# A change to a kernel

A Trainium2 kernel in raw Bass. Each change is traced through the code before it is run; then its result is given, and at the end why.

## The inputs

From the reference program:

~~~python
kernel_name = 'mk_adj_resnorm_d1_adj_r2_7becdf'
_drawn_inputs = setup_inputs
def setup_inputs(seed: int=0):
    np.random.seed(seed)
    _w = jnp.asarray
    def _rec_inputs():
        import jax
        import jax.numpy as jnp
        _gk = jax.random.key(seed)
        x = -0.0002928 + 1 * jax.random.normal(jax.random.fold_in(_gk, 1), (64, 128, 256), jnp.float32)
        _a = jax.random.bernoulli(jax.random.fold_in(_gk, 2), 0.125, (64, 128, 128))
        _a = jnp.logical_or(_a, jnp.swapaxes(_a, -1, -2))
        _a = jnp.logical_or(_a, jnp.eye(128, dtype=bool))
        adj = _a.astype(jnp.int32)
        return (x, adj)
    x, adj = _rec_inputs()
    def _L0_gnn_setup():
        import jax, jax.numpy as jnp
        import numpy as np
        L = 3
        D = 256
        B, N = (8, 512)
        EPS = 1e-05
        def layernorm(x, gamma, beta):
            mu = jnp.mean(x, axis=-1, keepdims=True)
            var = jnp.var(x, axis=-1, keepdims=True)
            return (x - mu) * jax.lax.rsqrt(var + EPS) * gamma + beta
        key = jax.random.key(seed)
        ks = jax.random.split(key, 12)
        s = 1.0 / np.sqrt(D)
        node_features = jax.random.normal(ks[0], (B, N, D), dtype=jnp.float32)
        adjacency_matrix = jax.random.randint(ks[1], (B, N, N), 0, 2, dtype=jnp.int32)
        return {'node_features': node_features, 'adjacency_matrix': adjacency_matrix, 'attn_w': jax.random.normal(ks[2], (L, 2 * D), dtype=jnp.float32) * (1.0 / np.sqrt(2 * D)), 'attn_b': jax.random.normal(ks[3], (L,), dtype=jnp.float32) * 0.01, 'W1': jax.random.normal(ks[4], (L, D, 4 * D), dtype=jnp.float32) * s, 'b1': jnp.zeros((L, 4 * D), dtype=jnp.float32), 'W2': jax.random.normal(ks[5], (L, 4 * D, D), dtype=jnp.float32) * (1.0 / np.sqrt(4 * D)), 'b2': jnp.zeros((L, D), dtype=jnp.float32), 'g1': jnp.ones((L, D), dtype=jnp.float32), 'beta1': jnp.zeros((L, D), dtype=jnp.float32), 'g2': jnp.ones((L, D), dtype=jnp.float32), 'beta2': jnp.zeros((L, D), dtype=jnp.float32)}
    _L0_gnn_all = _L0_gnn_setup()
    _L0_gnn_in = {k: v for k, v in _L0_gnn_all.items() if k in ('attn_w', 'attn_b', 'W1', 'b1', 'W2', 'b2', 'g1', 'beta1', 'g2', 'beta2')}
    del _L0_gnn_all
    return {'x': x, 'adj': adj, 'L0_gnn_attn_w': _L0_gnn_in['attn_w'], 'L0_gnn_attn_b': _L0_gnn_in['attn_b'], 'L0_gnn_W1': _L0_gnn_in['W1'], 'L0_gnn_b1': _L0_gnn_in['b1'], 'L0_gnn_W2': _L0_gnn_in['W2'], 'L0_gnn_b2': _L0_gnn_in['b2'], 'L0_gnn_g1': _L0_gnn_in['g1'], 'L0_gnn_beta1': _L0_gnn_in['beta1'], 'L0_gnn_g2': _L0_gnn_in['g2'], 'L0_gnn_beta2': _L0_gnn_in['beta2']}
def setup_inputs(seed=0):
    import zlib
    import numpy as np
    out = dict(_drawn_inputs(seed))
    spreads = {'L0_gnn_b1': (0.0, 0.1),
     'L0_gnn_b2': (0.0, 0.1),
     'L0_gnn_g1': (1.0, 0.2),
     'L0_gnn_beta1': (0.0, 0.1),
     'L0_gnn_g2': (1.0, 0.2),
     'L0_gnn_beta2': (0.0, 0.1)}
    factors = {'L0_gnn_attn_b': 64.0}
    for name, (base, spread) in spreads.items():
        noise = np.random.default_rng([zlib.crc32(name.encode()), seed]).standard_normal(out[name].shape)
        drawn = base * np.exp(spread * noise) if base else spread * noise
        out[name] = jnp.asarray(drawn.astype(out[name].dtype))
    for name, factor in factors.items():
        out[name] = (out[name] * factor).astype(out[name].dtype)
    return out
~~~

## The kernel

This version passes the check below. Parts that the changes do not touch are left out, as marked.

~~~python
from contextlib import ExitStack
import concourse.bass as bass
from concourse import mybir
ALU = mybir.AluOpType
ACT = mybir.ActivationFunctionType
F32 = mybir.dt.float32
F32R = mybir.dt.float32r
I32 = mybir.dt.int32
AX_X = mybir.AxisListType.X
P = 128
EPS = 1e-5
MASKED = 1e30
SLOPE = 0.2
def gnn_layers_resnorm_kernel(nc, x, adj, attn_w, attn_b, W1, b1, W2, b2, g1, beta1, g2, beta2, y_dram):
    B, N, D = x.shape
    L, _, F = W1.shape
    G = 4
    NG = B // G
    U = L * NG
# ... lines 20 to 23 left out
    Q = 32
    C = P // Q
    assert N == P and T == 512 and NG == 16 and KD == 2 and KF == 8
    with ExitStack() as ctx:
# ... lines 28 to 41 left out
        w1_parts = nc.dram_tensor("w1_parts", [L - 1, 2, KD * F // T, P, T], F32, kind="Internal").ap()
        w2_parts = nc.dram_tensor("w2_parts", [L - 1, 2, KF * D // T, P, T], F32, kind="Internal").ap()
        z_parts = nc.dram_tensor("z_parts", [P, GD], F32, kind="Internal").ap()
# ... lines 45 to 83 left out
        zt_raw = sb("zt_raw", [P, C, G * KD, Q])
# ... lines 85 to 92 left out
        x_input = w2_raw[:, 0:G, :].rearrange("p b d -> p (b d)")
# ... lines 94 to 110 left out
        y_in = sem("y_in")
        stored = sem("stored")
# ... lines 113 to 149 left out
        z1_blocks_done = sem("z1_blocks_done")
        z1_stored = sem("z1_stored")
        zt_in = sem("zt_in")
# ... lines 153 to 156 left out
        ht_lo_done = sem("ht_lo_done")
# ... lines 158 to 167 left out
        x_step = sem("x_step")
# ... lines 169 to 172 left out
        res3_done = sem("res3_done")
# ... lines 174 to 176 left out
        y_done = sem("y_done")
        held = sem("held")
        LAST = (L - 1) * NG
# ... lines 180 to 182 left out
        def group(u):
            return u % NG
        def layer(u):
            return u // NG
        def xg(u):
            return X[:, bass.ds(group(u) * GD, GD)]
        def xb(u, b):
            return X[:, bass.ds(group(u) * GD + b * D, D)]
        def last_b(b):
            return X[:, b * D:(b + 1) * D]
        def row(params, u):
            return params[:, bass.ds(layer(u), 1), :].rearrange("p o d -> p (o d)")
        def rows4(params, u):
            return params[:, bass.ds(layer(u), 1), :].broadcast_to([P, G, D])
        def col(params, u, c):
            return params[:, bass.ds(layer(u), 1), c]
        def flat(tile):
            return tile[:, :, :].rearrange("p a b -> p (a b)")
        def by_quarter(tile):
            return tile[:, :, :].rearrange("p n (a r) -> p n a r", a=C)
        def by_graph(ap):
            return ap.rearrange("p (b d) -> p b d", b=G)
        def need(eng, semaphore, value):
            if not isinstance(value, int) or value > 0:
                eng.wait_ge(semaphore, value)
        def hold(eng, semaphore, value):
            need(eng, semaphore, value)
            if not isinstance(value, int):
                eng.sem_inc(held, 1)
        def run_steps(eng, start, step, finish):
            start()
            step(0, close=False, raw=1, head=True)
            for l in range(L - 1):
                step(l * NG + 1, piece=(l + 1, 1, 0))
                with eng.Fori(1, PIECES) as j:
                    step(l * NG + 1 + j, piece=(l + 1, 1, j))
                with eng.Fori(0, PIECES) as j:
                    step(l * NG + 1 + PIECES + j, piece=(l + 1, 2, j))
                with eng.Fori(1 + 2 * PIECES, NG - 1) as g:
# ... lines 222 to 237 stand in the diff
            eng.tensor_tensor(by_graph(xg(u)), by_graph(xg(u)), rows4(g2_rows, u), ALU.mult).then_inc(x_step, 1)
        def shift_x(eng, u):
            hold(eng, x_step, 2 * u + 2)
            eng.tensor_tensor(by_graph(xg(u)), by_graph(xg(u)), rows4(beta2_rows, u), ALU.add).then_inc(x_step, 1)
        ctx.enter_context(nc.allow_non_contiguous_dma(reason="3072 small parameters go down the partitions, once"))
        block = ctx.enter_context(nc.Block())
        def rows_of(src):
            return src.rearrange("(o l) d -> o l d", o=1).broadcast_to([P, L, src.shape[1]])
        @block.sync
        def _(sp):
# ... lines 248 to 250 left out
            def load_adj(u):
                need(sp, blocked_done, u)
                sp.dma_start(by_graph(adj_in[:, :]),
                             adj[bass.ds(group(u) * G, G), :, :].rearrange("b i j -> i b j")
# ... lines 255 to 263 left out
            def store_piece(l, which, j):
                n = 2 * PIECES * (l - 1) + PIECES * (which - 1) + j
                parts, raw = (w1_parts, w1_raw) if which == 1 else (w2_parts, w2_raw)
                sp.wait_ge(piece_hi_done, n + 1)
                sp.dma_start(parts[l - 1, 0, bass.ds(j, 1), :, :].rearrange("o p f -> p (o f)"), piece_hi[:, :].bitcast(F32)
                             ).then_inc(piece_stored, 16)
                hold(sp, piece_lo_done, n + 1)
                sp.dma_start(parts[l - 1, 1, bass.ds(j, 1), :, :].rearrange("o p f -> p (o f)"),
                             flat(raw)[:, bass.ds(j * T, T)]).then_inc(piece_stored, 16)
# ... lines 273 to 275 left out
                    sp.wait_ge(hid_mm, KF * (l * NG - 1) + (half + 1) * KF // 2)
                    for part, tile in enumerate((w1_hi, w1_lo)):
                        sp.dma_start(tile[:, :, half * T:(half + 1) * T].bitcast(F32),
                                     w1_parts[l - 1, part, :, :, :].rearrange("(k h) p f -> h p k f", k=KD)[half]
                                     ).then_inc(w1_half_in[half], 16)
            def load_w2(l):
                sp.wait_ge(mlp_mm, 2 * l * NG)
                for part, tile in enumerate((w2_hi, w2_lo)):
                    sp.dma_start(flat(tile).rearrange("p (j f) -> p j f", f=T).bitcast(F32),
                                 w2_parts[l - 1, part, :, :, :].rearrange("j p f -> p j f")).then_inc(w2_parts_in, 16)
            def turn_z(u):
                sp.wait_ge(z1_blocks_done, u)
                sp.dma_start(z_parts, res1[:, :]).then_inc(z1_stored, 16)
                hold(sp, z1_stored, 16 * u)
                hold(sp, ht_lo_done, u)
                quarters = z_parts.rearrange("(a s) (c n) -> c s a n", a=C, c=C)
                for c in range(C):
                    sp.dma_start(zt_raw[c * Q:(c + 1) * Q, :, :, :].rearrange("p a n r -> p a (n r)"),
                                 quarters[c]).then_inc(zt_in, 16)
            def spread_sj(u):
                sp.wait_ge(sj_blocks_done, u - 1)
                sp.dma_start(sj_parts, sj_blocks[:, :]).then_inc(sj_stored, 16)
                hold(sp, neg_scores_done, u)
                hold(sp, sj_stored, 16 * (u - 1))
                sp.dma_start(sj_rows[:, :].rearrange("p (a n) -> p a n", a=C),
                             sj_parts.rearrange("(o a s) r -> o a s r", o=1, a=C)[:, :, 0:G, :]
                             .rearrange("o a b r -> o a (b r)").broadcast_to([P, C, G * Q])).then_inc(sj_in, 16)
            def start():
# ... lines 304 to 313 left out
                sp.dma_start(by_graph(adj_second[:, :]), adj[G:2 * G, :, :].rearrange("b i j -> i b j")
                             ).then_inc(adj_second_in, 16)
                load_x(2, 2, x_in[2])
                sp.wait_ge(rows_in, 16 * N_ROWS)
                sp.wait_ge(w2_in, 16)
                sp.wait_ge(adj_landed, 16)
                load_adj(2)
                attn_rows(1, L, x_in[3])
                load_x(4, 4, x_in[3])
                spread_sj(2)
                sp.wait_ge(adj_landed, 32)
# ... lines 325 to 332 stand in the diff
                    load_raw(raw)
                if piece is not None and piece[0] == 1 and piece[1] == 1:
                    j = piece[2]
# ... lines 336 to 359 stand in the diff
                    load_w1_halves(last_of + 1)
                if mix:
# ... lines 362 to 367 stand in the diff
            def finish():
                for i in range(2):
                    graphs = slice(B - G + i * G // 2, B - G + (i + 1) * G // 2)
                    sp.wait_ge(last_y_done[i], G // 2)
                    sp.dma_start(y_dram[graphs, :, :].rearrange("b i d -> i b d"),
                                 by_graph(X[:, 0:GD])[:, i * G // 2:(i + 1) * G // 2, :]).then_inc(stored, 16)
                sp.wait_ge(stored, 16 * (NG + 1))
            run_steps(sp, start, step, finish)
        @block.gpsimd
        def _(pool):
            def offsets(u):
                pool.wait_ge(blocked_done, u + 1)
                hold(pool, neg_si_done, u + 1)
                for b in range(G):
                    pool.tensor_scalar(offset[:, b * N:(b + 1) * N], offset[:, b * N:(b + 1) * N], MASKED,
                                       neg_si[:, b:b + 1], ALU.mult, ALU.add).then_inc(offset_done, 1)
            def split(raw, hi, lo, n, hi_done, lo_done):
                pool.tensor_scalar(hi, raw, 1.0, 0.0, ALU.mult, ALU.add).then_inc(hi_done, 1)
                pool.wait_ge(hi_done, n + 1)
                pool.tensor_tensor(lo, raw, hi.bitcast(F32), ALU.subtract).then_inc(lo_done, 1)
# ... lines 388 to 393 left out
            def split_piece(l, which, j):
                n = 2 * PIECES * (l - 1) + PIECES * (which - 1) + j
                raw, landed = (w1_raw, w1_in) if which == 1 else (w2_raw, w2_in)
                part = flat(raw)[:, bass.ds(j * T, T)]
                pool.wait_ge(landed, 16 * l + 16)
                hold(pool, piece_stored, 32 * n)
                pool.tensor_copy(piece_hi[:, :], part).then_inc(piece_hi_done, 1)
                hold(pool, piece_hi_done, n + 1)
                pool.tensor_tensor(part.bitcast(F32R), part, piece_hi[:, :].bitcast(F32), ALU.subtract
                                   ).then_inc(piece_lo_done, 1)
            def scales(n, first, moments_done, moments, scratch, norm_step, scratch_used):
                var, rstd, nmean, shift = (scratch[:, i, :] for i in range(4))
                pool.wait_ge(moments_done, G * n + G + first)
                hold(pool, scratch_used, G * n + first)
                pool.tensor_scalar(var, moments[:, :, 1], EPS, None, ALU.add).then_inc(norm_step, 1)
# ... lines 409 to 413 left out
            def scales1(u):
                scales(u, 0, moments1_done, moments1, scratch1, norm1_step, z1_done)
            def scales2(u):
                pool.wait_ge(x_step, 2 * u + 1)
                scales(u, 1, moments2_done, moments2, scratch2, norm2_step, z2_done)
            def normalise3(u):
                n = u - LAST
                scales(n, 0, moments3_done, moments3, scratch3, norm3_step, y_done)
                hold(pool, norm3_step, 4 * n + 4)
# ... lines 423 to 428 stand in the diff
                pool.tensor_tensor(last, last, rows4(beta2_rows, U - 1), ALU.add).then_inc(last_input_done, 1)
            def normalise_last(i):
                for b in range(i * G // 2, (i + 1) * G // 2):
                    pool.tensor_scalar(last_b(b), last_b(b), scratch3[:, 1, b:b + 1], scratch3[:, 3, b:b + 1],
                                       ALU.mult, ALU.add).then_inc(last_y_done[i], 1)
            def scale_residual(u):
                hold(pool, z1_done, G * u + G)
                pool.tensor_tensor(by_graph(xg(u)), by_graph(z1[:, :]), rows4(g1_rows, u), ALU.mult
                                   ).then_inc(q_step, 1)
            def shift_residual(u):
                pool.wait_ge(c1_done, 1)
                hold(pool, q_step, 2 * u + 1)
                pool.tensor_tensor(by_graph(xg(u)), by_graph(xg(u)), rows4(c1_rows, u), ALU.add
                                   ).then_inc(q_step, 1)
            def start():
# ... lines 444 to 446 left out
                for i, free in enumerate((z2_done, x_step)):
# ... lines 448 to 452 left out
                                       pattern=[[-1, P]], channel_multiplier=1).then_inc(ident_done, 1)
                pool.wait_ge(norm_const, 1)
                offsets(0)
                split_w1()
                offsets(1)
                scales1(0)
                offsets(2)
                pool.wait_ge(rows_in, 16 * N_ROWS)
# ... lines 461 to 489 stand in the diff
                n = U - 1 - LAST
                scales(n, 0, moments3_done, moments3, scratch3, norm3_step, y_done)
                pool.wait_ge(norm3_step, 4 * n + 4)
                normalise_last(1)
            run_steps(pool, start, step, finish)
        @block.scalar
        def _(act):
            def x_high(u):
                need(act, mix_mm, 2 * u)
                need(act, x_lo_done, u)
                act.activation(x_hi[:, :], xg(u), ACT.Copy).then_inc(x_hi_done, 1)
            def softmax_numerators(u):
                act.wait_ge(neg_max_done, u + 1)
                need(act, pt_mm, u)
                need(act, row_inv_done, u)
# ... lines 505 to 508 left out
            def pt_high(u):
                act.wait_ge(pt_mm, u + 1)
                need(act, mix_mm, 2 * u)
                need(act, pt_done, u)
                act.activation(pt_hi[:, :], ps_scores[:, :], ACT.Copy).then_inc(pt_hi_done, 1)
# ... lines 514 to 517 left out
            def normalise1(u):
                act.wait_ge(norm1_step, 4 * u + 4)
                if isinstance(u, int) and u == 1:
                    act.wait_ge(zt_mm, 1)
                else:
                    need(act, z1_blocks_done, u - 1)
                need(act, q_step, 2 * u - 1)
                normalise((lambda b: z1[:, b * D:(b + 1) * D]), (lambda b: res1[:, b * D:(b + 1) * D]), scratch1,
                          z1_done)
# ... lines 527 to 537 left out
            def h_high(u):
                hold(act, zt_in, 16 * C * u)
                for k in range(KD):
                    part = zt_raw[:, :, :, :].rearrange("p a (b k) r -> p k a b r", k=KD)[:, k]
                    act.activation(part, part, ACT.Identity, bias=col(beta1_cols, u, k), scale=col(g1_cols, u, k)
                                   ).then_inc(ht_step, 1)
                act.wait_ge(hid_mm, KF * u)
                act.wait_ge(ht_lo_done, u)
                hold(act, ht_step, KD * u + KD)
                act.activation(by_quarter(ht_hi), zt_raw[:, :, :, :].rearrange("p a n r -> p n a r"), ACT.Copy
                               ).then_inc(ht_hi_done, 1)
            def gelu(u, c):
                act.wait_ge(hid_mm, KF * u + c + 1)
                if c == 0:
                    need(act, mlp_mm, 2 * u)
# ... lines 553 to 558 left out
            def start():
# ... lines 560 to 577 left out
                softmax_numerators(0)
                pt_high(0)
                act.wait_ge(x_in[1], 16)
                x_high(1)
                normalise1(0)
                softmax_numerators(1)
                act.wait_ge(cols_in, 16 * N_COLS)
                first_h_high()
# ... lines 586 to 593 stand in the diff
                        if head and c == 1:
                            act.wait_ge(x_in[2], 16)
                            x_high(2)
                        if head and c == 4:
# ... lines 598 to 614 stand in the diff
                act.wait_ge(norm3_step, 4 * (U - 1 - LAST) + 4)
                for b in range(G // 2):
                    act.activation(last_b(b), last_b(b), ACT.Identity, bias=scratch3[:, 3, b:b + 1],
                                   scale=scratch3[:, 1, b:b + 1]).then_inc(last_y_done[0], 1)
            run_steps(act, start, step, finish)
        @block.vector
        def _(dve):
            def token_dots(u, part=None, late=0):
                first_units = isinstance(u, int) and u < 4
                if part != 1:
                    dve.wait_ge(x_in[min(u, 2) if first_units else 3], 16 if first_units else 48)
                    need(dve, x_late, 16 * late)
                    need(dve, neg_si_done, u)
                if part != 0:
                    if isinstance(u, int) and u <= 2:
                        need(dve, scores_mm, u)
                    else:
                        dve.wait_ge(sj_blocks_done, u - 2)
                for n in range(G if part == 1 else 0, G if part == 0 else 2 * G):
                    b = n % G
                    weights, dot = (wi_rows, si_raw) if n < G else (wj_rows, neg_sj)
                    need(dve, dots_done, 2 * G * u + n - 1)
# ... lines 637 to 640 left out
                if not (isinstance(u, int) and u < 2):
                    dve.wait_ge(dots_done, 2 * G * u + 2 * G)
                    need(dve, sj_stored, 16 * (u - 2))
                    dve.transpose(sj_blocks[:, :], neg_sj[:, :]).then_inc(sj_blocks_done, 1)
                dve.wait_ge(dots_done, 2 * G * u + G)
                need(dve, offset_done, G * u)
                dve.tensor_scalar(neg_si[:, :], si_raw[:, :], bias_attn[:, bass.ds(layer(u), 1)], None, ALU.subtract
                                  ).then_inc(neg_si_done, 1)
            def compare(u):
                second = isinstance(u, int) and u == 1
                if second:
                    dve.wait_ge(adj_second_in, 16)
                else:
                    dve.wait_ge(adj_landed, 16 if isinstance(u, int) and u == 0 else 16 * u)
                need(dve, neg_scores_done, u)
                dve.tensor_tensor(by_graph(offset[:, :]), by_graph(adj_second[:, :] if second else adj_in[:, :]),
                                  neg_ident[:, :].unsqueeze(1).broadcast_to([P, G, N]), ALU.is_le
                                  ).then_inc(blocked_done, 1)
            def masked_scores(u):
                first = isinstance(u, int) and u < 2
# ... lines 661 to 665 left out
                need(dve, prob_done, G * u)
                if first:
                    dve.tensor_tensor(neg_scores[:, :], ps_scores[:, :], offset[:, :], ALU.add
                                      ).then_inc(neg_scores_done, 1)
                else:
                    dve.tensor_tensor(neg_scores[:, :].rearrange("p (b a r) -> p b a r", b=G, a=C),
                                      sj_rows[:, :].rearrange("p (a b r) -> p b a r", b=G, a=C),
                                      offset[:, :].rearrange("p (b a r) -> p b a r", b=G, a=C), ALU.add
                                      ).then_inc(neg_scores_done, 1)
            def leaky_minimum(u):
# ... lines 676 to 679 left out
                dve.tensor_reduce(neg_max[:, :], by_graph(neg_scores[:, :]), AX_X, ALU.min).then_inc(neg_max_done, 1)
            def invert_sums(u):
                dve.wait_ge(prob_done, G * u + G)
                need(dve, res1_done, G * u)
                dve.reciprocal(row_inv[:, :], row_sum[:, :]).then_inc(row_inv_done, 1)
            def x_low(u):
                dve.wait_ge(x_hi_done, u + 1)
                need(dve, mix_mm, 2 * u)
                dve.tensor_tensor(x_lo[:, :], xg(u), x_hi[:, :].bitcast(F32), ALU.subtract).then_inc(x_lo_done, 1)
            def pt_low(u):
                dve.wait_ge(pt_hi_done, u + 1)
                need(dve, mix_mm, 2 * u)
                dve.tensor_tensor(pt_lo[:, :], ps_scores[:, :], pt_hi[:, :].bitcast(F32), ALU.subtract
                                  ).then_inc(pt_done, 1)
            def add_mix(u, i):
                if i == 0:
                    dve.wait_ge(row_inv_done, u + 1)
                    need(dve, z1_done, G * u)
                    if not (isinstance(u, int) and u < 2):
                        dve.wait_ge(z1_stored, 16 * (u - 1))
                dve.wait_ge(mix_mm, 2 * u + i + 1)
                for b in range(i * G // 2, (i + 1) * G // 2):
                    dve.scalar_tensor_tensor(res1[:, b * D:(b + 1) * D], ps_mix[:, b // 2, (b % 2) * D:(b % 2 + 1) * D],
                                             row_inv[:, b:b + 1], xb(u, b), ALU.mult, ALU.add).then_inc(res1_done, 1)
            def statistics(n, first, src, src_done, per_src, stats, stats_done, moments_done):
                need(dve, moments_done, G * n + first)
                for b in range(G):
                    if b % (G // per_src) == 0:
                        (hold if per_src == 1 else need)(dve, src_done, per_src * n + b // (G // per_src) + 1)
                    dve.bn_stats(stats[:, b, :], src(b)).then_inc(stats_done, 1)
            def aggregate(n, first, stats, stats_done, moments, moments_done, norm_step):
                need(dve, norm_step, 4 * n + first)
                hold(dve, stats_done, G * n + G)
                for b in range(G):
                    dve.bn_aggr(moments[:, b, :], stats[:, b, :]).then_inc(moments_done, 1)
            def statistics1(u):
                statistics(u, 0, (lambda b: res1[:, b * D:(b + 1) * D]), res1_done, G, stats1, stats1_done,
                           moments1_done)
            def aggregate1(u):
                aggregate(u, 0, stats1, stats1_done, moments1, moments1_done, norm1_step)
            def z_blocks(u):
                dve.wait_ge(z1_done, G * u + G)
                dve.transpose(res1[:, :].rearrange("p (c n r) -> p c n r", c=C, n=G * KD),
                              z1[:, :].rearrange("p (n c s) -> p c n s", n=G * KD, c=C)).then_inc(z1_blocks_done, 1)
# ... lines 724 to 729 left out
            def h_low(u):
                dve.wait_ge(ht_hi_done, u + 1)
                dve.wait_ge(hid_mm, KF * u)
                dve.tensor_tensor(by_quarter(ht_lo), zt_raw[:, :, :, :].rearrange("p a n r -> p n a r"),
                                  by_quarter(ht_hi).bitcast(F32), ALU.subtract).then_inc(ht_lo_done, 1)
            def act_low(u, c):
                dve.wait_ge(act_hi_done, KF * u + c + 1)
                if c == 0:
                    need(dve, mlp_mm, 2 * u)
                dve.tensor_tensor(act_lo[:, c, :], ps_hid[c % 3][:, :], act_hi[:, c, :].bitcast(F32), ALU.subtract
                                  ).then_inc(act_lo_done, 1)
            def add_mlp(u):
                dve.wait_ge(q_step, 2 * u + 2)
                dve.wait_ge(z2_done, G * u + 1)
                for i in range(2):
                    dve.wait_ge(mlp_mm, 2 * u + i + 1)
                    dve.tensor_tensor(res2[:, i * T:(i + 1) * T], ps_mlp[:, i, :],
                                      X[:, bass.ds(group(u) * GD + i * T, T)], ALU.add).then_inc(res2_done, 1)
            def statistics2(u):
                statistics(u, 1, (lambda b: res2[:, b * D:(b + 1) * D]), res2_done, 2, stats2, stats2_done,
                           moments2_done)
            def aggregate2(u):
                aggregate(u, 1, stats2, stats2_done, moments2, moments2_done, norm2_step)
            def add_last_input(u):
                dve.wait_ge(norm2_step, 4 * u + 5)
                for b in range(G):
                    dve.scalar_tensor_tensor(res2[:, b * D:(b + 1) * D], res2[:, b * D:(b + 1) * D],
                                             scratch2[:, 2, b:b + 1], row(g2_rows, u), ALU.add, ALU.mult
                                             ).then_inc(last_scaled, 1)
                dve.wait_ge(last_input_done, 1)
                for b in range(G):
                    dve.wait_ge(last_scaled, b + 1)
                    last = dve.scalar_tensor_tensor(last_b(b), res2[:, b * D:(b + 1) * D], scratch2[:, 1, b:b + 1],
                                                    last_b(b), ALU.mult, ALU.add)
                last.then_inc(res3_done, 1)
            def add_input(u):
                n = u - LAST
                dve.wait_ge(x_step, 2 * u + 3)
                dve.wait_ge(y_in, 16 * n + 16)
                need(dve, stored, 16 * n)
                dve.tensor_tensor(y, xg(u), x_input, ALU.add).then_inc(res3_done, 1)
            def statistics3(u, src=lambda b: y[:, b * D:(b + 1) * D]):
                n = u - LAST
                statistics(n, 0, src, res3_done, 1, stats3, stats3_done, moments3_done)
            def aggregate3(u):
                aggregate(u - LAST, 0, stats3, stats3_done, moments3, moments3_done, norm3_step)
            def start():
# ... lines 777 to 785 left out
                x_low(0)
                invert_sums(0)
                pt_low(0)
                token_dots(1)
                compare(1)
                add_mix(0, 0)
                add_mix(0, 1)
                statistics1(0)
                aggregate1(0)
                masked_scores(1)
                leaky_minimum(1)
                token_dots(2)
                compare(2)
                x_low(1)
                first_h_low()
                invert_sums(1)
                pt_low(1)
                masked_scores(2)
# ... lines 804 to 811 stand in the diff
                if close:
                    add_mlp(t - 1)
                low(0)
                if head:
# ... lines 816 to 868 stand in the diff
                aggregate3(U - 1)
            run_steps(dve, start, step, finish)
        @block.tensor
        def _(pe):
            def split_product(dst, products, done=None):
                last = None
                for n, (stationary, moving) in enumerate(products):
                    last = pe.matmul(dst, stationary, moving, start=(n == 0), stop=(n == len(products) - 1))
                if done is not None:
                    last.then_inc(done, 1)
            def spread_scores(u):
                pe.wait_ge(dots_done, 2 * G * u + 2 * G)
                need(pe, pt_done, u)
# ... lines 882 to 885 left out
            def transpose_probs(u):
                pe.wait_ge(prob_done, G * u + G)
                if isinstance(u, int) and u < 2:
# ... lines 889 to 894 left out
            def mix_neighbours(u):
                pe.wait_ge(pt_done, u + 1)
                pe.wait_ge(x_lo_done, u + 1)
                if isinstance(u, int) and u == 1:
                    pe.wait_ge(ht_lo_done, 1)
                else:
                    need(pe, res1_done, G * u)
                for b in range(G):
                    tok, feat = slice(b * N, (b + 1) * N), slice(b * D, (b + 1) * D)
                    split_product(ps_mix[:, b // 2, (b % 2) * D:(b % 2 + 1) * D],
                                  [(pt_hi[:, tok], x_hi[:, feat]), (pt_hi[:, tok], x_lo[:, feat]),
                                   (pt_lo[:, tok], x_hi[:, feat])],
                                  mix_mm if b % 2 else None)
# ... lines 908 to 915 left out
            def first_product(u, c, first_of=None):
# ... lines 917 to 920 left out
                if isinstance(u, int) and u == 0 and c == 0:
                    pe.wait_ge(w1_split, 1)
                if first_of is not None and c % (KF // 2) == 0:
                    pe.wait_ge(w1_half_in[c // (KF // 2)], 32 * first_of)
                if c == 0:
                    pe.wait_ge(ht_hi_done, u + 1)
                need(pe, act_lo_done, KF * u + max(c - 2, 0))
# ... lines 928 to 935 left out
            def second_product(u, b, first_of=None):
                tok = slice(b * N, (b + 1) * N)
                dst = ps_mlp[:, b // 2, (b % 2) * D:(b % 2 + 1) * D]
                if b == 0:
                    if isinstance(u, int) and u == 0:
                        pe.wait_ge(w2_split, 1)
                    if first_of is not None:
                        pe.wait_ge(w2_parts_in, 32 * first_of)
                    need(pe, res2_done, 2 * u)
                for c in range(KF):
                    if b == 0:
                        pe.wait_ge(act_hi_done, KF * u + c + 1)
                    pe.matmul(dst, act_hi[:, c, tok], w2_hi[:, c, :], start=(c == 0), stop=False)
                    pe.matmul(dst, act_hi[:, c, tok], w2_lo[:, c, :], start=False, stop=False)
                for c in range(KF):
                    if b == 0:
                        pe.wait_ge(act_lo_done, KF * u + c + 1)
                    last = pe.matmul(dst, act_lo[:, c, tok], w2_hi[:, c, :], start=False, stop=(c == KF - 1))
                if b % 2:
                    last.then_inc(mlp_mm, 1)
            def start():
                pe.wait_ge(ident_done, 4)
                spread_scores(0)
                transpose_probs(0)
                mix_neighbours(0)
# ... lines 961 to 968 stand in the diff
                        if head and c == 0:
# ... lines 970 to 984 stand in the diff
            run_steps(pe, start, step, finish)
_INS = ['x', 'adj', 'L0_gnn_attn_w', 'L0_gnn_attn_b', 'L0_gnn_W1', 'L0_gnn_b1', 'L0_gnn_W2', 'L0_gnn_b2',
        'L0_gnn_g1', 'L0_gnn_beta1', 'L0_gnn_g2', 'L0_gnn_beta2']
_OUTS = [((64, 128, 256), 'float32')]
def kernel(**inputs):
    import numpy as _np
    import concourse.bacc as _bacc
    from concourse import mybir as _mybir
# ... lines 993 to 1006 left out
~~~

## The check

Each version is built for the chip and then run in the instruction-level simulator with its race detector on. The run must end, and the outputs must be finite and agree with the reference within bounds. A version can fail by a data race, a semaphore race, a deadlock, NaN or inf, wrong values, a read of memory that it has not written, or a refusal by the build. The simulator fills memory that was never written with NaN and refuses most reads of bytes that still belong to an earlier tile.

## Change 1, to the kernel above

~~~diff
--- before.py
+++ after.py
@@ -222,16 +222,15 @@
                     step(l * NG + g)
                 step(l * NG + NG - 1, last_of=l)
                 step(l * NG + NG, first_of=l + 1, raw=l + 2 if l + 2 < L else None)
-            step(LAST + 1)
-            step(LAST + 2, out=True)
+            step(LAST + 1, add=True)
+            step(LAST + 2, add=True, out=True)
             with eng.Fori(LAST + 3, U - 4) as t:
-                step(t, out=True, write=True)
-            step(U - 4, out=True, write=True, dots=False)
-            step(U - 3, out=True, write=True, dots=False, scores=False)
-            step(U - 2, out=True, write=True, dots=False, scores=False, mix=False)
-            step(U - 1, out=True, write=True, before_last=True, dots=False, scores=False, mix=False, ahead=False)
-            step(U, out=True, write=True, update=False, dots=False, scores=False, mix=False, mlp=False, ahead=False)
-            step(U + 1, write=True, dots=False, scores=False, mix=False, mlp=False, close=False, ahead=False)
+                step(t, add=True, out=True)
+            step(U - 4, add=True, out=True, dots=False)
+            step(U - 3, add=True, out=True, dots=False, scores=False)
+            step(U - 2, add=True, out=True, dots=False, scores=False, mix=False)
+            step(U - 1, out=True, before_last=True, dots=False, scores=False, mix=False, ahead=False)
+            step(U, out=True, tail=True, update=False, dots=False, scores=False, mix=False, mlp=False, ahead=False)
             finish()
         def scale_x(eng, u):
             hold(eng, z2_done, G * u + G + 1)
@@ -325,8 +324,9 @@
                 load_adj(3)
                 spread_sj(3)
                 sp.wait_ge(adj_landed, 48)
-            def step(t, dots=True, scores=True, mix=True, mlp=True, close=True, out=False, write=False,
-                     piece=None, last_of=None, first_of=None, raw=None, update=True, before_last=False, ahead=True, head=False):
+            def step(t, dots=True, scores=True, mix=True, mlp=True, close=True, out=False,
+                     piece=None, last_of=None, first_of=None, raw=None, update=True, before_last=False, ahead=True, head=False,
+                     add=False, tail=False):
                 if dots:
                     load_adj(t + 4)
                 if raw is not None:
@@ -336,24 +336,16 @@
                     need(sp, x_late, 16 * j)
                     sp.dma_start(X[:, bass.ds(8 * GD + 2 * GD * j, 2 * GD)].rearrange("p (b d) -> p b d", b=2 * G),
                                  x[bass.ds(8 * G + 2 * G * j, 2 * G), :, :].rearrange("b i d -> i b d")).then_inc(x_late, 16)
-                if out:
-                    need(sp, res3_done, t - 2 - LAST)
+                if add or before_last:
+                    n = t - 1 - LAST
+                    need(sp, res3_done, n)
+                    if not (isinstance(n, int) and n == 0):
+                        hold(sp, y_in, 16 * n)
                     sp.dma_start(by_graph(x_input),
-                                 x[bass.ds(group(t - 2) * G, G), :, :].rearrange("b i d -> i b d")).then_inc(y_in, 16)
+                                 x[bass.ds(group(t - 1) * G, G), :, :].rearrange("b i d -> i b d")).then_inc(y_in, 16)
                 if before_last:
                     sp.dma_start(by_graph(X[:, 0:GD]), x[B - G:B, :, :].rearrange("b i d -> i b d")
                                  ).then_inc(last_input_in, 16)
-                if write:
-                    u = t - 3
-                    sp.wait_ge(y_done, G * (u - LAST) + G)
-                    sp.dma_start(y_dram[bass.ds(group(u) * G, G), :, :].rearrange("b i d -> i b d"), by_graph(y)
-                                 ).then_inc(stored, 16)
-                if out:
-                    hold(sp, y_in, 16 * (t - 2 - LAST) + 16)
-                if write:
-                    hold(sp, stored, 16 * (t - 3 - LAST) + 16)
-                if piece is not None:
-                    store_piece(*piece)
                 if head:
                     turn_z(1)
                 if last_of is not None:
@@ -362,6 +354,16 @@
                     turn_z(t + 2)
                 if dots:
                     spread_sj(t + 4)
+                if piece is not None:
+                    store_piece(*piece)
+                if out:
+                    n = t - 2 - LAST
+                    if not (isinstance(n, int) and n == 0):
+                        hold(sp, stored, 16 * n)
+                    hold(sp, y_done, G * n + G)
+                    sp.dma_start(y_dram[bass.ds(group(t - 2) * G, G), :, :].rearrange("b i d -> i b d"), by_graph(y)
+                                 ).then_inc(stored, 16)
+                if dots:
                     hold(sp, adj_landed, 16 * t + 64)
                 if last_of is not None:
                     load_w2(last_of + 1)
@@ -423,6 +425,13 @@
                 for b in range(G):
                     pool.tensor_scalar(y[:, b * D:(b + 1) * D], y[:, b * D:(b + 1) * D], scratch3[:, 1, b:b + 1],
                                        scratch3[:, 3, b:b + 1], ALU.mult, ALU.add).then_inc(y_done, 1)
+            def add_input(u):
+                n = u - LAST
+                hold(pool, x_step, 2 * u + 3)
+                hold(pool, y_in, 16 * n + 16)
+                if not (isinstance(n, int) and n == 0):
+                    hold(pool, stored, 16 * n)
+                pool.tensor_tensor(y, xg(u), x_input, ALU.add).then_inc(res3_done, 1)
             def shift_last_input():
                 pool.wait_ge(last_input_in, 16)
                 last = by_graph(X[:, 0:GD])
@@ -461,29 +470,32 @@
                 pool.tensor_tensor(c1_rows[:, :, :], c1_rows[:, :, :], b2_rows[:, :, :], ALU.add).then_inc(c1_done, 1)
                 scale_residual(0)
                 split_w2()
-            def step(t, dots=True, scores=True, mix=True, mlp=True, close=True, out=False, write=False,
-                     piece=None, last_of=None, first_of=None, raw=None, update=True, before_last=False, ahead=True, head=False):
+            def step(t, dots=True, scores=True, mix=True, mlp=True, close=True, out=False,
+                     piece=None, last_of=None, first_of=None, raw=None, update=True, before_last=False, ahead=True, head=False,
+                     add=False, tail=False):
                 if head:
                     scales1(1)
                     shift_residual(0)
                     offsets(3)
                 if ahead:
                     scale_residual(t + 1)
-                if piece is not None:
-                    split_piece(*piece)
+                if mix:
+                    scales1(t + 2)
                 if ahead:
                     shift_residual(t + 1)
                 if close:
                     scales2(t - 1)
-                if mix:
-                    scales1(t + 2)
                 if out:
                     normalise3(t - 2)
+                if piece is not None:
+                    split_piece(*piece)
                 if before_last:
                     shift_last_input()
                 if close and update and not before_last:
                     scale_x(pool, t - 1)
                     shift_x(pool, t - 1)
+                if add:
+                    add_input(t - 1)
                 if dots:
                     offsets(t + 4)
             def finish():
@@ -586,8 +598,9 @@
                 pt_high(1)
                 softmax_numerators(2)
                 load_table(ACT.Gelu)
-            def step(t, dots=True, scores=True, mix=True, mlp=True, close=True, out=False, write=False,
-                     piece=None, last_of=None, first_of=None, raw=None, update=True, before_last=False, ahead=True, head=False):
+            def step(t, dots=True, scores=True, mix=True, mlp=True, close=True, out=False,
+                     piece=None, last_of=None, first_of=None, raw=None, update=True, before_last=False, ahead=True, head=False,
+                     add=False, tail=False):
                 if mlp:
                     for c in range(KF):
                         gelu(t, c)
@@ -598,17 +611,17 @@
                             normalise1(1)
                         if head and c == 5:
                             pt_high(2)
+                if mix:
+                    normalise1(t + 2)
+                if ahead:
+                    h_high(t + 1)
                 if scores:
                     softmax_numerators(t + 3)
-                if ahead:
-                    h_high(t + 1)
-                if mix:
-                    normalise1(t + 2)
-                if scores:
-                    pt_high(t + 3)
                     x_high(t + 3)
                 if close and update:
                     normalise2(t - 1)
+                if scores:
+                    pt_high(t + 3)
                 if ahead:
                     load_table(ACT.Gelu)
             def finish():
@@ -804,8 +817,9 @@
                 leaky_minimum(2)
                 compare(3)
                 token_dots(3)
-            def step(t, dots=True, scores=True, mix=True, mlp=True, close=True, out=False, write=False,
-                     piece=None, last_of=None, first_of=None, raw=None, update=True, before_last=False, ahead=True, head=False):
+            def step(t, dots=True, scores=True, mix=True, mlp=True, close=True, out=False,
+                     piece=None, last_of=None, first_of=None, raw=None, update=True, before_last=False, ahead=True, head=False,
+                     add=False, tail=False):
                 def low(c):
                     if mlp:
                         act_low(t, c)
@@ -816,53 +830,61 @@
                     add_mix(1, 0)
                     add_mix(1, 1)
                 low(1)
+                if mix and not head:
+                    add_mix(t + 2, 0)
+                    add_mix(t + 2, 1)
                 low(2)
                 if head:
                     statistics1(1)
                     aggregate1(1)
-                if close:
-                    statistics2(t - 1)
-                    aggregate2(t - 1)
+                if mix and not head:
+                    statistics1(t + 2)
                 low(3)
                 if head:
                     x_low(2)
+                if mix and not head:
+                    aggregate1(t + 2)
                 low(4)
                 if head:
                     invert_sums(2)
                     z_blocks(1)
                     pt_low(2)
+                if close:
+                    statistics2(t - 1)
                 low(5)
+                if close:
+                    aggregate2(t - 1)
+                low(6)
+                low(7)
+                if head:
+                    add_mix(2, 0)
+                    add_mix(2, 1)
+                    statistics1(2)
+                    aggregate1(2)
+                if tail:
+                    add_input(t - 2)
+                if out:
+                    statistics3(t - 2)
+                    aggregate3(t - 2)
                 if scores:
                     masked_scores(t + 3)
                     leaky_minimum(t + 3)
-                low(6)
-                low(7)
                 if mix:
-                    add_mix(t + 2, 0)
-                    add_mix(t + 2, 1)
-                    statistics1(t + 2)
-                    aggregate1(t + 2)
-                if scores:
-                    invert_sums(t + 3)
-                if out:
-                    add_input(t - 2)
-                    statistics3(t - 2)
-                    aggregate3(t - 2)
-                if ahead:
-                    h_low(t + 1)
+                    z_blocks(t + 2)
                 if dots:
                     compare(t + 4)
                     token_dots(t + 4, 0, 0 if head else piece[2] if piece is not None and piece[:2] == (1, 1) else 4)
-                if mix:
-                    z_blocks(t + 2)
-                if scores:
-                    pt_low(t + 3)
-                    x_low(t + 3)
+                if ahead:
+                    h_low(t + 1)
                 if before_last:
                     scale_x(dve, t - 1)
                     shift_x(dve, t - 1)
                 if dots:
                     token_dots(t + 4, 1)
+                if scores:
+                    x_low(t + 3)
+                    invert_sums(t + 3)
+                    pt_low(t + 3)
             def finish():
                 add_last_input(U - 1)
                 statistics3(U - 1, last_b)
@@ -961,8 +983,9 @@
                 spread_scores(1)
                 transpose_first_z()
                 transpose_probs(1)
-            def step(t, dots=True, scores=True, mix=True, mlp=True, close=True, out=False, write=False,
-                     piece=None, last_of=None, first_of=None, raw=None, update=True, before_last=False, ahead=True, head=False):
+            def step(t, dots=True, scores=True, mix=True, mlp=True, close=True, out=False,
+                     piece=None, last_of=None, first_of=None, raw=None, update=True, before_last=False, ahead=True, head=False,
+                     add=False, tail=False):
                 if mlp:
                     for c in range(KF):
                         first_product(t, c, first_of)
@@ -970,15 +993,15 @@
                             mix_neighbours(1)
                         if head and c == 1:
                             transpose_probs(2)
-                if mix:
-                    mix_neighbours(t + 2)
+                        if mix and c == (6 if head else 1):
+                            mix_neighbours(t + 2)
                 if mlp:
                     second_product(t, 0, first_of)
                     second_product(t, 1)
+                    second_product(t, 2)
                 if scores:
                     transpose_probs(t + 3)
                 if mlp:
-                    second_product(t, 2)
                     second_product(t, 3)
             def finish():
                 pass
~~~

### Trace

1. Hunks in order.
 - run_steps: `write` goes, `add` and `tail` come, step U+1 goes.
 - SP: the `x_input` load (`y_in`) moves one step earlier. The `y` store (`stored`) moves to `t-2`, after `spread_sj`. `store_piece` moves after `turn_z`.
 - Pool: new `add_input` (`y`, X, `x_input`, `res3_done`); `scales1` moves up and `split_piece` moves down.
 - ACT: `normalise1(t+2)` and `h_high(t+1)` now precede softmax, with `normalise1` first.
 - DVE: `add_mix` and `statistics1` move between the `low` calls, `z_blocks(t+2)` moves before `h_low(t+1)`, and `x_low`/`invert_sums`/`pt_low` go last.
 - PE: `mix_neighbours(t+2)` after c=1 (c=6 in head), `transpose_probs` before the last product.

2. Counts. U=48, LAST=32. Loads of `x_input` run at t=33..46 (`add`) and t=47 (`before_last`), so n=0..14. Pool adds units 32..45 and DVE adds 46 at t=48. That is 15 `res3_done` increments, then one more from `add_last_input`. Stores run at t=34..48 for units 32..46: 15 of them, plus two halves in finish, and `16 * (NG + 1)` = 272 = 17*16. The counts agree.

3. Is `x_input` overwritten early? The load for n does `need(sp, res3_done, n)`, which means add n-1 has finished reading, and `hold(sp, y_in, 16 * n)`. At n=0 the first is skipped. The bytes are `w2_raw`, whose last piece is split at t=24 and stored by SP. The wait on those stores, at t=31, lies in left-out lines, and the move from step 34 to 33 does not cross it. Nothing is found here.

4. Is `y` safe under Pool's write? `add_input(t-1)` waits `stored` 16*n, and the store for n-1 waited `y_done` 4*(n-1)+4, which came after `moments3_done`, after all `bn_stats`. At t=48 DVE waits `stored` 224, so store 13 is complete. `statistics3` waits `res3_done` n+1. Both adds take fp32 SBUF operands, legal for either engine. X is read after `x_step` 2u+3, the count `shift_x` leaves. `y` is ordered.

5. Does SP deadlock with Pool? At t, SP stores `t-2` after `spread_sj(t+4)`, which needs DVE's `token_dots(t+4, 1)` of step t. DVE reaches it after `statistics3(t-2)`, which needs Pool's add of step t-1. That add needs the store of SP step t-1. `token_dots(t+4)` also needs `offset_done` 4*(t+4), from Pool step t-1. Each edge goes back to an earlier step or an earlier position in the step, so no cycle forms.

6. Does PE's earlier `mix_neighbours` block? For t=5 it needs `pt_done` 8, `x_lo_done` 8 and `res1_done` 28, all produced in DVE step 4. In head, c=6 for unit 2 needs `pt_done` 3, given after `low(4)`; `first_product(0,6)` needs only `act_lo_done` 4. DVE's `add_mix(7)` needs `z1_stored` 96, the write in `turn_z(6)` of SP step 4. This closes.

7. `split_piece` and `store_piece` are both later. Store n waits `piece_hi_done` from Pool's same step, behind `scales1` and `scales2`, whose moments come from DVE without needing SP's later work. `turn_z` now precedes the store. No cycle.

8. `turn_z` uses one DRAM buffer, `z_parts`, for every unit. It does `sp.wait_ge(z1_blocks_done, u)`, writes `z_parts` from `res1`, holds `z1_stored` and `ht_lo_done`, then issues four DMAs that read `z_parts` into `zt_raw` with `then_inc(zt_in, 16)`. What keeps the write for u from the four reads for u-1? The only wait printed ahead of the write is `z1_blocks_done` ≥ u. `ht_lo_done` ≥ u comes after the write, so it does not protect it.

9. In the version before, `z_blocks(t+2)` stood after `h_low(t+1)` on DVE, which waits `ht_hi_done` t+2. `h_high(t+1)` gives that after `hold(act, zt_in, 16 * C * u)` with u=t+1. ACT also ran `h_high(t+1)` before `normalise1(t+2)`, so `z1_done` carried the same fact. Either path put the reads for t+1 before `z1_blocks_done` t+2.

10. After the change, both paths are turned round. ACT runs `normalise1(t+2)` then `h_high(t+1)`; DVE runs `z_blocks(t+2)`, `compare`, `token_dots`, `h_low(t+1)`. For t=5: SP step 4 issues the four reads for unit 6, which bring `zt_in` to 16*4*6=384. ACT observes 384 only in `h_high(6)`, after `normalise1(7)`. `z_blocks(7)` raises `z1_blocks_done` to 7, and SP writes `z_parts` for unit 7. The first waiter on 384 is not an ancestor of that write.

11. Could another chain carry it? `normalise1(7)` waits `norm1_step`, `z1_blocks_done` 6 and `q_step` 13; none leads to `zt_in` 384. `add_mix(7)` waits `z1_stored` 96, which covers unit 6's write to `z_parts`, not the reads from it. `masked_scores(8)` depends on `sj_in`, raised by DMAs issued after those reads on the same queue. The Trainium skill's DMA page says completion is not FIFO per issuing engine, that nothing orders DMAs across the 16 engines, and that the completion semaphore is the ordering available. The write spans 128 partitions and each read 32, so they divide over the engines differently. The head has the same shape: `turn_z(1)` then `turn_z(2)` in step 0, with `h_high(1)` after `normalise1(2)`.

12. Other reuse: `zt_raw` is rewritten after `ht_lo_done` u, still ahead of those DMAs. `res1` is rewritten after `z1_stored`. `sj_parts` is rewritten after `sj_blocks_done`, which follows `masked_scores` and its `sj_in`. These hold.

13. Weighing: counts, the `y` path and the dependency order close. The write-after-read on `z_parts` in DRAM lost both of its orders and recurs at every unit from 2 on. Values would probably still be right in the simulator's timing, since much work lies between, but the two DMA accesses are unordered. The forecast is a data race reported by the detector.

Verdict before the run: it fails with a data race (chance of passing: 12 in 100).

### Result

The version failed with a data race.

~~~text
RaceCondition: Single-core race (core 0)
WRITE(z_parts) without proper synchronization with prior op READ(z_parts) that updates zt_in to 16, but this WRITE only waited on zt_in >= 0. Both are SDMA packets (numbered per (queue, engine) ring, over the whole run, in the order their producers registered them): prior is packets on HWDGE queue of SP (qSPDynamicHW) engines 0,1,2,3,4,5,6,7,8,9,10,11,12,13,14,15 (#21 on engine 0); current is packets on HWDGE queue of SP (qSPDynamicHW) engines 0,1,2,3,4,5,6,7,8,9,10,11,12,13,14,15 (#25 on engine 0): the two DMAs spray these bytes over their engines differently (or the simulator does not know w [cut]
Prior Instruction I-92 :  SP DMACopy wait:S[ht_lo_done]>=1 out=[dt.float32@zt_raw_set:[[1024, 32], [256, 4], [1, 256]]] in=[dt.float32@z_parts_set:[[1024, 32], [32768, 4], [1, 256]]] queue=qSPDynamicHW mode=Copy oob_is_err=True cce_op=AluOpType.bypass single_packet=False ant_dge_precooked=True  update:S[zt_in]+=16
Current Instruction I-97 :  SP DMACopy wait:S[z1_blocks_done]>=2 out=[dt.float32@z_parts_set:[[1024, 128], [1, 1024]]] in=[dt.float32@res1_set:[[1024, 128], [1, 1024]]] queue=qSPDynamicHW mode=Copy oob_is_err=True cce_op=AluOpType.bypass single_packet=False ant_dge_precooked=True  update:S[z1_stored]+=16
~~~

## Trying a fix

Step 11 names this head case: I-92 is the first of `turn_z(1)`'s four reads, `zt_in` to 16; I-97 is `turn_z(2)`'s write, waiting `z1_blocks_done` 2. SP must first wait for `16 * C * (u - 1)`: 64 at unit 2. One wait inside `turn_z` covers every unit.

~~~diff
--- before.py
+++ after.py
@@ -284,4 +284,5 @@
                                  w2_parts[l - 1, part, :, :, :].rearrange("j p f -> p j f")).then_inc(w2_parts_in, 16)
             def turn_z(u):
+                hold(sp, zt_in, 16 * C * (u - 1))
                 sp.wait_ge(z1_blocks_done, u)
                 sp.dma_start(z_parts, res1[:, :]).then_inc(z1_stored, 16)
~~~

Unit 1 skips the new wait; from unit 2 it counts exactly the four reads per earlier unit, all issued by SP and needing nothing further, so it adds no cycle. The next `zt_in` increments follow it. The new engine orders remain intact. The remaining risk is a second race hidden by this early one, chiefly in `y`, `x_input` or piece storage, where some waits and allocations are left out. Chance of passing: 82 in 100.

The patched version passed the check.

The run confirms that SP's wait in `turn_z` cures the reported fault and that no second one shows in the simulator; the patched version was not run on a chip. The forecast's "four reads per earlier unit" starts at unit 1, since 16 * 4 * (2 - 1) is 64. Given up is any overlap of a `z_parts` write, or SP's later work, with the preceding reads. A DVE wait before `z_blocks` is another place to mend.

## Why change 1 failed

In the passing kernel, `h_high(t + 1)` stood before `normalise1(t + 2)` on ACT, and `h_low(t + 1)` stood before `z_blocks(t + 2)` on DVE. Either order put the reads ahead of the rewrite.

The deciding rule is in the Trainium skill's DMA page: sharing a queue orders nothing across engines; a completion semaphore does. A chip lacks the same order, so a late read could take the next unit's bytes; how often is not run.

The trace in hindsight. The verdict of a data race was right. Steps 8 to 10 and the head pair of step 11 decided it and hold: step 8 found no printed wait on the reads, step 9 named both protections, step 10 showed them reversed, and step 11 named the head pair. Step 13's "recurs at every unit from 2 on" is not shown, since the message reports only the head pair. In the loop, SP issues `spread_sj`'s store after the four reads and waits for its full `sj_stored` count before the next `turn_z`. Within one ring a later packet's write comes after an earlier packet's read, so step 11's remark that completion is not FIFO does not rule out an order there. The waits on the `w2_raw` stores in step 3 and on `sj_in` in step 12 rest on left-out lines. Step 13's "Values would probably still be right" is a guess, not run. The failing run stopped at `z_parts` and left the later steps open; the patched version passed the whole check with the moved `y`, `x_input` and piece work in place, so no deadlock and no second race was found there.

To carry over. When a reordering on compute queues moves a consumer of DMA data past the instruction whose semaphore lets the buffer be rewritten, check that the rewriting DMA still waits, directly or through another engine, on the completion count of the earlier reads, unless something else orders the two, such as each overwriting packet following the read of its bytes in the same ring.
